# A change to a kernel

A Trainium2 kernel in raw Bass. Each change is traced through the code before it is run; then its result is given, and at the end why.

## The inputs

From the reference program:

~~~python
kernel_name = 'mk_macaron_d1_jaxref_r4_03c174'
~~~

The reference program's inputs, by name, type and shape:

~~~text
L0_attn_x: float32 [1, 4096, 256]
L0_attn_ln_w: float32 [256]
L0_attn_ln_b: float32 [256]
L0_attn_W_in: float32 [256, 1096]
L0_attn_dt_bias: float32 [8]
L0_attn_A_log: float32 [8]
L0_attn_D: float32 [8]
L0_attn_rms_w: float32 [512]
L0_attn_W_out: float32 [512, 256]
L0_ffn_wqkv: float32 [2, 256, 1536]
L0_ffn_q_scale: float32 [2, 64]
L0_ffn_k_scale: float32 [2, 64]
L0_ffn_wo: float32 [2, 512, 256]
L0_ffn_ln_g: float32 [2, 256]
L0_ffn_ln_b: float32 [2, 256]
L0_ffn_w1: float32 [2, 256, 1364]
L0_ffn_b1: float32 [2, 1364]
L0_ffn_w2: float32 [2, 682, 256]
L0_ffn_b2: float32 [2, 256]
~~~

## The kernel

This version passes the check below. Parts that the changes do not touch are left out, as marked.

~~~python
import numpy as np
import concourse.bass as bass
from concourse import mybir
from contextlib import ExitStack
F32 = mybir.dt.float32
F32R = mybir.dt.float32r
BF16 = mybir.dt.bfloat16
ALU = mybir.AluOpType
ACT = mybir.ActivationFunctionType
AX = mybir.AxisListType
P = 128
N = 4096
DIM = 256
KT = DIM // P
HEADS, HD = 8, 64
INNER = HEADS * HD
OT = INNER // P
HID = 682
HC = -(-HID // P)
HTAIL = HID - (HC - 1) * P
LAYERS = 2
DOWN_LAG = 5
QW = 4
QUAD = QW * P
QUADS = N // QUAD
TRIPS = LAYERS * QUADS
REGION = (QUADS + 1) * QUAD
QK_SCALE = 8.0
MASKED = -1.0e30
START = 1
# ... lines 31 to 44 left out
FAC = 0
B2 = FAC + 4 * HD
LG, LB = B2 + DIM, B2 + DIM + KT
B1A = LB + KT
B1G = B1A + HC
SMALL = B1G + HC
# ... lines 51 to 53 left out
def region_row(g):
    return (g + (g >> 3) + 1) * QUAD
def macaron_program(nc, t, blocks=(0, 1), mamba=True):
    ctx = ExitStack()
    with ctx:
# ... lines 59 to 62 left out
        def sem(name):
            return ctx.enter_context(nc.semaphore(name))
        ident = sb("ident", [P, P])
        mask_first = sb("mask_first", [P, 2 * P])
        mask_rest = sb("mask_rest", [P, 2 * P])
        halfpow = sb("halfpow", [P, 16])
        eps = sb("eps", [P, 2, QW])
        gap = sb("gap", [P, 1])
        half = sb("half", [P, 1])
        zrow = sb("zrow", [1, DIM])
        small_raw = sb("small_raw", [P, LAYERS, SMALL])
# ... lines 74 to 82 left out
        u_in = sb("u_in", [P, QW, DIM])
# ... lines 84 to 105 left out
        x1 = sb("x1", [P, QW, DIM])
        x1s = sb("x1s", [P, 2, 2, P])
        stats = sb("stats", [P, 2, 2, 6])
# ... lines 109 to 121 left out
        xres = sb("xres", [P, 2, 2, DIM])
        x2 = sb("x2", [P, 2, 2, DIM])
        ln_mv = sb("ln_mv", [P, QW, 2])
        ln_v = sb("ln_v", [P, QW])
        ln_r = sb("ln_r", [P, QW])
        QK = ps("QK", 1024)
        VB = ps("VB", 512)
        SC = [ps("SC0", 512), ps("SC1", 512)]
        TP = [ps("TP0", 512), ps("TP1", 512)]
# ... lines 131 to 134 left out
        tri, after, ones = u_shift[:, 0, :], u_shift[:, 1, :], u_shift[:, 2, :]
        mp = small[:, 0:MSMALL]
        mh, mhf = hT[0], hTf[0]
        xln = x1
        hm = x2[:].rearrange("p a t c -> p (a t) c")
# ... lines 140 to 158 left out
        tiny = pT_flat[:, 1, 3 * P:4 * P]
        (v_, av_, e_, d_, r_, s_, s2_, p_, dt_, dth_, a_) = [tiny[:, k * NH:(k + 1) * NH] for k in range(11)]
# ... lines 161 to 166 stand in the diff
        names = """sp_steps const_loaded const_done zero_stored small_done u_loaded0 u_loaded1 u_loaded2 u_loaded3
            rope_loaded0 rope_loaded1 rope_loaded2 rope_loaded3 raw_qkv raw_o raw_1 raw_2
# ... lines 169 to 171 left out
            k_sum nmraw_done negmax exp_done ptA ptD v_sb rinv_done o_norm
# ... lines 173 to 179 stand in the diff
            m_yd m_upd m_t2 m_t3 m_y2 m_sq m_rv m_rms m_yn m_stmp m_state m_yT_psum m_yT_hi m_yT m_mo m_out m_out_stored
            m_u0""".split()
        S = {}
        for nme in names:
            S[nme] = sem(nme)
        mix = (mamba and len(blocks) == 2) or blocks == ()
        LN0 = QUADS if blocks else 0
        block = ctx.enter_context(nc.Block())
        x_in, x_out = t["x_in"], t["x_out"]
        U = t["u_dram"]
        def start_counts(engine, part):
            for nme in names[part::5]:
                engine.sem_inc(S[nme], START)
        def rows(T, row, count=P):
            return T[bass.ds(row, count), :]
        def rowtiles(T, row, tiles, c0=0, c1=DIM):
            return T[bass.ds(row, tiles * P), c0:c1].rearrange("(t p) c -> p t c", p=P)
# ... lines 197 to 230 stand in the diff
                sp.dma_start(wqkv_raw[:], t["wqkv"][l].rearrange("(k p) n -> p k n", p=P)).then_inc(S["raw_qkv"], 16)
                sp.dma_start(wo_raw[:], t["wo"][l].rearrange("(k p) n -> p k n", p=P)).then_inc(S["raw_o"], 16)
                for k in range(KT):
                    sp.dma_start(w1_raw[:, k, :, 0:HID], t["w1"][l, k * P:(k + 1) * P, :].rearrange("p (s n) -> p s n", s=2)).then_inc(S["raw_1"], 16)
                sp.dma_start(w2_raw[:, 0:HC - 1, :], t["w2"][l, 0:(HC - 1) * P, :].rearrange("(k p) n -> p k n", p=P)).then_inc(S["raw_2"], 16)
                sp.dma_start(w2_raw[0:HTAIL, HC - 1, :], t["w2"][l, (HC - 1) * P:HID, :]).then_inc(S["raw_2"], 16)
            def load_window(b, g, j):
                row = region_row(g) + j * P
                sp.dma_start(u_in[:, j, :], rows(U, row)).then_inc(S[f"u_loaded{j}"], 16)
                sp.dma_start(u_shift[:, j, :], U[bass.ds(row - 1, P), P:DIM]).then_inc(S[f"u_loaded{j}"], 16)
                sp.dma_start(rope_raw[:, j].rearrange("p a b c -> p (a b c)"),
                             t["rope"][bass.ds((g & 7) * QUAD + j * P, P), :]).then_inc(S[f"rope_loaded{j}"], 16)
            def shift_x1(i, h):
                done = S[f"x1s_loaded{h}"]
                sp.dma_start(x1s[1:P, h], x1[0:P - 1, 2 * h:2 * h + 2, P:DIM]).then_inc(done, 16)
                if h:
                    sp.dma_start(x1s[0:1, h], x1[P - 1:P, 1:3, P:DIM]).then_inc(done, 16)
                else:
                    sp.dma_start(x1s[0:1, h, 1], x1[P - 1:P, 0, P:DIM]).then_inc(done, 16)
                    with sp.If((i & (QUADS - 1)) == 0):
                        sp.dma_start(x1s[0:1, h, 0], zrow[0:1, 0:P]).then_inc(done, 16)
                    with sp.Else():
                        sp.dma_start(x1s[0:1, h, 0], x1[P - 1:P, QW - 1, P:DIM]).then_inc(done, 16)
            def stack(b):
# ... lines 255 to 273 stand in the diff
                    load_window(b, 0, j)
                for name, per in (("wqkv_ready", 1), ("rest_ready", 3)):
                    sp.wait_ge(S[name], START + (2 * b + 1) * per)
                load_weights(1)
                with sp.Fori(0, TRIPS) as i:
                    tokens = (i & (QUADS - 1)) * QUAD
                    for j in range(QW):
# ... lines 281 to 284 left out
                        sp.wait_ge(S[f"u_stored{j // 2}"], START + 16 * (base + i + 2))
                        settle()
                        sp.wait_ge(S["fold_done"], START + 65 * b + 4 * i + j + 1)
                        settle()
                        load_window(b, i + 1, j)
                        if j % 2:
# ... lines 291 to 297 stand in the diff
                        sp.wait_ge(S[f"u_stored{h}"], START + 16 * (base + 8 + i))
                        settle()
                        sp.dma_start(rowtiles(U, region_row(i) + REGION + h * 2 * P, 2), x2[:, h]).then_inc(S[f"u_stored{h}"], 16)
                        sp.wait_ge(S[f"out_done{h}"], START + 16 * b + i + 1)
                        sp.dma_start(rowtiles(x_out[b], tokens + h * 2 * P, 2), xres[:, h]).then_inc(S[f"out_stored{h}"], 16)
                for h in range(2):
                    sp.wait_ge(S[f"out_stored{h}"], START + 16 * (16 * b + 16))
                    sp.wait_ge(S[f"u_stored{h}"], START + 16 * (base + 24))
            def state_space():
                src = t["m_in"]
# ... lines 308 to 342 left out
                    sp.dma_start(rowtiles(t["m_out"], q * QUAD, QW), xsum).then_inc(S["m_out_stored"], 16)
# ... lines 344 to 361 left out
        def _(pe):
# ... lines 363 to 416 left out
            def attention(b, i, j):
# ... lines 418 to 434 left out
                def weigh(hp):
# ... lines 436 to 444 left out
                    for hh, h in enumerate(pair_heads(hp)):
                        for s in range(2):
                            slot = (0, QW - 1)[s] if j == 0 else j - 1 + s
# ... lines 448 to 492 left out
            def feed_forward(b, i):
                w3 = 64 * b + 4 * i + 3
                ring = [SC[0], SC[1], TP[1]]
                for h in range(2):
# ... lines 497 to 532 left out
                    for c in range(HC):
                        ins = down(1, c)
                    ins.then_inc(S["w2_out"], 1)
            def state_space():
# ... lines 537 to 543 stand in the diff
                        ins = split_product(out, [a[:, k, 0:P] for a in mh], [a[:, k, c0:c0 + n] for a in w_in],
                                            k == 0, k == KT - 1)
# ... lines 546 to 549 left out
                def transpose_bc(x, s):
# ... lines 551 to 554 left out
                    nc.tensor.transpose(TP[1][0:D_STATE, P:2 * P], bcr[s][:, D_STATE:2 * D_STATE], ident[:]).then_inc(S["m_bcT_psum"], 1)
                def sums(x):
                    pe.wait_ge(S["m_bcT"], START + x + 1)
                    nc.tensor.matmul(TP[1][:, 2 * P:3 * P], bcT[:, 0:P], bcT[:, P:2 * P], start=True, stop=True)
                    pe.wait_ge(S["m_a"], START + x + 1)
                    for n, left in enumerate((tri, after, ones)):
                        ins = nc.tensor.matmul(TP[1][:, 3 * P + n * NH:3 * P + (n + 1) * NH], left, a_, start=True, stop=True)
# ... lines 562 to 568 stand in the diff
                def transpose_y(m):
                    pe.wait_ge(S["m_yn"], START + m + 1)
                    for c in range(OT):
                        ins = nc.tensor.transpose(TP[0][:, c * P:(c + 1) * P],
# ... lines 573 to 583 left out
                in_project(QK[:, INNER:2 * INNER], INNER, INNER, "m_x_proj")
# ... lines 585 to 592 stand in the diff
                        x = m + 1
# ... lines 594 to 597 left out
                        pe.wait_ge(S["m_out"], START + (m if j == 0 else m - 1))
                        if j:
# ... lines 600 to 605 stand in the diff
                        pe.wait_ge(S["m_MT"], START + m + 1)
# ... lines 607 to 615 left out
                        pe.wait_ge(S["m_t1"], START + m + 1)
# ... lines 617 to 626 stand in the diff
            for b in blocks:
# ... lines 628 to 630 left out
            if not blocks:
                state_space()
# ... lines 633 to 638 stand in the diff
            def hi_qkv(n):
# ... lines 640 to 644 left out
            def xT_high(x):
                act.wait_ge(S["xT_psum"], START + x + 1)
                nc.scalar.activation(xT[0][:], TP[0][:, 0:DIM], ACT.Copy).then_inc(S["xT_hi"], 1)
# ... lines 648 to 701 left out
            def feed_forward(b, i):
                for h in range(2):
# ... lines 704 to 706 left out
                    for c in range(HC):
# ... lines 708 to 712 left out
                        nc.scalar.activation(gl[:, c % 2, :], (SC[0], SC[1], TP[1])[c % 3][:, 0:2 * P], ACT.Gelu,
                                             bias=small[:, B1G + c:B1G + c + 1]).then_inc(S["gelu_done"], 1)
                    if h == 0:
                        hidden_in(f + 1, hTf[1], TP[0])
# ... lines 717 to 722 stand in the diff
                v_out(65 * b, 0)
                qT_out(65 * b)
                with act.Fori(0, TRIPS) as i:
# ... lines 726 to 735 left out
            def state_space():
                A = nc.scalar.activation
                act.wait_ge(S["m_par"], START + 16 * 11)
                A(w_in[0], w_in_raw, ACT.Copy)
                for c in range(OT):
                    A(w_out[0][:, c, :], w_out_raw[:, c, :], ACT.Copy, scale=small[:, RMSW + c:RMSW + c + 1])
                A(small[:, NEGA:NEGA + NH], small[:, NEGA:NEGA + NH], ACT.Exp).then_inc(S["m_par_done"], 1)
# ... lines 743 to 749 stand in the diff
                    act.wait_ge(S["m_b_proj"], START + x + 1)
                    A(tbc, VB[:, 0:2 * D_STATE], ACT.Tanh, scale=0.5).then_inc(S["m_tbc"], 1)
                    act.wait_ge(S["m_v"], START + x + 1)
                    A(av_, v_, ACT.Abs).then_inc(S["m_abs"], 1)
                    act.wait_ge(S["m_abs"], START + x + 1)
                    A(e_, av_, ACT.Exp, scale=-1.0).then_inc(S["m_e"], 1)
                def gates_xz(x):
                    act.wait_ge(S["m_x_proj"], START + x + 1)
                    A(sq[:, INNER:2 * INNER], QK[:, INNER:2 * INNER], ACT.Tanh, scale=0.5).then_inc(S["m_tx"], 1)
                    act.wait_ge(S["m_z_proj"], START + x + 1)
                    A(sq[:, 0:INNER], QK[:, 0:INNER], ACT.Tanh, scale=0.5).then_inc(S["m_tz"], 1)
                def yT_high(m):
                    act.wait_ge(S["m_yT_psum"], START + m + 1)
                    A(oT[0][:].rearrange("p c t -> p (c t)"), TP[0][:], ACT.Copy).then_inc(S["m_yT_hi"], 1)
                def decays(x, s):
                    act.wait_ge(S["m_misc"], START + x + 1)
                    A(ex[s], TP[1][:, 3 * P:3 * P + 3 * NH], ACT.Exp).then_inc(S["m_ex"], 1)
                    act.wait_ge(S["m_MT"], START + x)
                    act.wait_ge(S["m_d"], START + x + 1)
                    for n in range(2):
                        ins = A(decay[:, n * 4 * P:(n + 1) * 4 * P], SC[n][:], ACT.Exp)
                    ins.then_inc(S["m_L"], 1)
# ... lines 772 to 779 stand in the diff
                        x = m + 1
                        gates_bcdt(x)
# ... lines 782 to 794 stand in the diff
                    state_space()
            if not blocks:
                state_space()
        @block.vector
        def _(dve):
            V_ = nc.vector
            start_counts(dve, 3)
            def split_lo(raw, pair, hi_done, n, done):
                dve.wait_ge(S[hi_done], START + n)
                V_.tensor_tensor(pair[1], raw, pair[0].bitcast(F32), ALU.subtract).then_inc(S[done], 1)
# ... lines 805 to 813 left out
            def rope_products(x, xs, part, done):
# ... lines 815 to 820 left out
                src = QK[:, part * INNER:(part + 1) * INNER].rearrange("p (h d) -> p h d", d=HD)
# ... lines 822 to 910 left out
            def norm_stats(f, loaded, h):
                dve.wait_ge(S[f"x1s_loaded{h}"], START + loaded)
                for tt in range(2):
                    V_.bn_stats(stats[:, tt, 0, :], x1[:, 2 * h + tt, 0:P])
                    ins = V_.bn_stats(stats[:, tt, 1, :], x1s[:, h, tt, :])
                ins.then_inc(S["stats_done"], 1)
                dve.wait_ge(S["stats_done"], START + f + 1)
                V_.memset(gap[:], 0.0)
                for tt in range(2):
                    ins = V_.bn_aggr(mv[:, tt, :], stats[:, tt].rearrange("p a s -> p (a s)"))
                ins.then_inc(S["mv_done"], 1)
            def normalise(f, h):
                dve.wait_ge(S["rstd_done"], START + f + 1)
                for tt in range(2):
                    for k, src in ((0, x1[:, 2 * h + tt, 0:P]), (1, x1s[:, h, tt, :])):
                        ins = V_.tensor_scalar(hn[h][:, tt, k * P:(k + 1) * P], src, mv[:, tt, 0:1], rstd[:, tt:tt + 1],
                                               ALU.subtract, ALU.mult)
                ins.then_inc(S["hn_done"], 1)
# ... lines 929 to 933 left out
            def feed_forward(b, i):
                w3 = 64 * b + 4 * i + 3
                for h in range(2):
# ... lines 937 to 939 left out
                    for c in range(HC):
# ... lines 941 to 945 left out
                        V_.scalar_tensor_tensor(gf[:, c % 2, :], (SC[0], SC[1], TP[1])[c % 3][:, 2 * P:4 * P],
                                                small[:, B1A + c:B1A + c + 1], gl[:, c % 2, :],
                                                ALU.add, ALU.mult).then_inc(S["gf_done"], 1)
                        dve.wait_ge(S["gf_done"], START + 6 * f + c + 1)
                        V_.tensor_copy(gg[0][:, c, :], gf[:, c % 2, :]).then_inc(S["gg_hi"], 1)
                        if c == HC - 1:
                            dve.wait_ge(S["gg_hi"], START + 6 * f + 6)
                            dve.wait_ge(S["gg_ready"], START + 6 * f + 5)
                            V_.tensor_tensor(gg[1][:, c, :], gf[:, c % 2, :], gg[0][:, c, :].bitcast(F32),
                                             ALU.subtract).then_inc(S["gg_ready"], 1)
# ... lines 956 to 959 left out
                    if h == 0:
                        normalise(f + 1, 1)
                        hidden_split(f + 1, 1)
                    dve.wait_ge(S["w2_out"], START + f + 1)
# ... lines 964 to 990 stand in the diff
                xT_low(65 * b)
# ... lines 992 to 998 left out
                with dve.Fori(0, TRIPS) as i:
                    for j in range(QW):
                        if j == QW - 1:
                            with dve.If(i == QUADS - 1):
                                lo_qkv(2 * b + 2)
                                dve.wait_ge(S["fold_done"], START + 65 * b + 32)
                                V_.tensor_copy(small[:, FAC:B2], small_raw[:, 1, FAC:B2]).then_inc(S["small_done"], 1)
# ... lines 1006 to 1010 left out
            def state_space():
                T = V_.tensor_tensor
                def heads(a):
                    return a.unsqueeze(2).to_broadcast([a.shape[0], NH, HD])
# ... lines 1015 to 1042 stand in the diff
                    dve.wait_ge(S["m_hT_hi"], START + x + 1)
                    T(mh[1][:, :, 0:P], mhf[:, :, 0:P], mh[0][:, :, 0:P].bitcast(F32), ALU.subtract).then_inc(S["m_hT"], 1)
                STEPS = LOG1P_TERMS + 8
                def gates_bcdt(x, slot, tabs):
# ... lines 1047 to 1050 left out
                    V_.scalar_tensor_tensor(bc2, tbc, 1.0, VB[:, 0:2 * D_STATE], ALU.add, ALU.mult).then_inc(S["m_v"], 1)
# ... lines 1052 to 1103 left out
                def cb_out(x):
                    dve.wait_ge(S["m_ex"], START + x + 1)
                    dve.wait_ge(S["m_MT"], START + x)
                    T(scT, TP[1][:, 2 * P:3 * P], tri, ALU.mult).then_inc(S["m_scT"], 1)
                def weights(x):
                    dve.wait_ge(S["m_L"], START + x + 1)
                    dve.wait_ge(S["m_scT"], START + x + 1)
                    T(mT.rearrange("p (h l) -> p h l", h=NH), decay.rearrange("p (h l) -> p h l", h=NH),
                      scT.unsqueeze(1).to_broadcast([P, NH, P]), ALU.mult).then_inc(S["m_MT"], 1)
# ... lines 1113 to 1116 left out
                T(w_in[1], w_in_raw, w_in[0].bitcast(F32), ALU.subtract)
                for c in range(OT):
                    ins = V_.scalar_tensor_tensor(w_out[1][:, c, :], w_out_raw[:, c, :], small[:, RMSW + c:RMSW + c + 1],
# ... lines 1120 to 1135 stand in the diff
                        x = m + 1
                        gates_bcdt(x, (j + 1) % QW, q + (2 if j == QW - 1 else 1))
# ... lines 1138 to 1141 left out
                        dve.wait_ge(S["m_yd"], START + m + 1)
                        dve.wait_ge(S["m_t1"], START + m + 1)
# ... lines 1144 to 1149 stand in the diff
                        cb_out(x)
                        gate_z(x)
                        dve.wait_ge(S["m_stmp"], START + m + 1)
                        dve.wait_ge(S["m_upd"], START + m + 1)
                        T(state, s_tmp, OB[0:D_STATE, :], ALU.add).then_inc(S["m_state"], 1)
                        if j:
# ... lines 1156 to 1169 stand in the diff
                            dve.wait_ge(S["m_out"], START + 4 * q + 4)
                            for tt in range(QW):
                                ins = V_.bn_stats(stats[:, tt // 2, tt % 2, :], xsum[:, tt, :])
                            ins.then_inc(S["ln_stats"], 1)
                            dve.wait_ge(S["ln_stats"], START + LN0 + q + 1)
# ... lines 1175 to 1177 left out
                            ins.then_inc(S["ln_mv"], 1)
                            dve.wait_ge(S["ln_rstd"], START + LN0 + q + 1)
                            for h in range(2):
                                dve.wait_ge(S[f"u_stored{h}"], START + 16 * (24 * len(blocks[:1]) + q))
# ... lines 1182 to 1191 left out
            V_.memset(eps[:, 0, :], EPS_LN)
            V_.memset(eps[:, 1, :], EPS_SSM)
            for l in range(LAYERS):
# ... lines 1195 to 1200 stand in the diff
                V_.tensor_scalar(small_raw[:, l, FAC + HD:FAC + HD + HD // 2], small_raw[:, l, FAC + HD:FAC + HD + HD // 2], -QK_SCALE, None, ALU.mult)
                V_.tensor_scalar(small_raw[:, l, FAC + HD + HD // 2:FAC + 2 * HD], small_raw[:, l, FAC + HD + HD // 2:FAC + 2 * HD], QK_SCALE, None, ALU.mult)
                ins = V_.tensor_scalar(small_raw[:, l, FAC + 3 * HD:FAC + 3 * HD + HD // 2], small_raw[:, l, FAC + 3 * HD:FAC + 3 * HD + HD // 2], -1.0, None, ALU.mult)
            ins.then_inc(S["const_done"], 2)
            dve.wait_ge(S["const_done"], START + 3)
# ... lines 1206 to 1212 left out
        def _(pool):
            G = nc.gpsimd
# ... lines 1215 to 1248 left out
            def feed_forward(b, i):
                add_bias(b, i, 0)
                for h in range(2):
                    f = 2 * (16 * b + i) + h
                    for c in range(HC - 1):
                        pool.wait_ge(S["gg_hi"], START + 6 * f + c + 1)
                        G.tensor_tensor(gg[1][:, c, :], gf[:, c % 2, :], gg[0][:, c, :].bitcast(F32), ALU.subtract).then_inc(S["gg_ready"], 1)
# ... lines 1256 to 1261 left out
                    G.tensor_tensor(hn_tile[:], flat, half[:].to_broadcast([P, 2 * DIM]), ALU.mult).then_inc(S["x2_half"], 1)
                    pool.wait_ge(S["x2_half"], START + f + 1)
# ... lines 1264 to 1279 stand in the diff
                        nj = (j + 1) % QW
# ... lines 1281 to 1286 left out
            def state_space():
# ... lines 1288 to 1290 left out
                def root(n, which, mv_n):
                    pool.wait_ge(S["m_mv"], START + mv_n)
                    T(mvar[:, which], mmv[:, which, :, 1], eps[:, which, :], ALU.add).then_inc(S["m_var"], 1)
                    pool.wait_ge(S["m_var"], START + mv_n)
                    T(mrs[:, which], mvar[:, which], halfpow[:, 0:QW], ALU.pow).then_inc(S["m_rstd"], 1)
# ... lines 1296 to 1316 left out
                with pool.Fori(0, QUADS) as q:
                    for j in range(QW):
                        m = 4 * q + j
                        pool.wait_ge(S["m_state"], START + m + 1)
                        T(s_tmp.rearrange("p (h d) -> p h d", h=NH), state.rearrange("p (h d) -> p h d", h=NH),
                          ex[j % 2][0:D_STATE, 2 * NH:3 * NH].unsqueeze(2).to_broadcast([D_STATE, NH, HD]), ALU.mult).then_inc(S["m_stmp"], 1)
                        a_masked(m + 1)
                        pool.wait_ge(S["m_t2"], START + m + 1)
# ... lines 1325 to 1335 stand in the diff
                    T(ln_r[:], ln_v[:], halfpow[:, 0:QW], ALU.pow).then_inc(S["ln_rstd"], 1)
# ... lines 1337 to 1342 stand in the diff
                if b == 0 and mix:
                    state_space()
            if not blocks:
# ... lines 1346 to 1370 left out
def build(nc, arrays, blocks=(0, 1)):
# ... lines 1372 to 1374 left out
    t["u_dram"] = nc.dram_tensor("u_dram", ((LAYERS + 2) * REGION, DIM), F32, kind="Internal").ap()
# ... lines 1376 to 1405 left out
~~~

## The check

Each version is built for the chip and then run in the instruction-level simulator with its race detector on. The run must end, and the outputs must be finite and agree with the reference within bounds. A version can fail by a data race, a semaphore race, a deadlock, NaN or inf, wrong values, a read of memory that it has not written, or a refusal by the build. The simulator fills memory that was never written with NaN and refuses most reads of bytes that still belong to an earlier tile.

## Change 1, to the kernel above

~~~diff
--- before.py
+++ after.py
@@ -161,6 +161,8 @@
         ex = [probs_flat[:, 0, k * 3 * NH:(k + 1) * 3 * NH] for k in range(2)]
         ssum, rms, rmsh = [tiny[:, 14 * NH + k:14 * NH + k + 1] for k in range(3)]
         s_tmp = probs_flat[0:D_STATE, 1]
+        ln_in = [x1[:], x2[:].rearrange("p a t c -> p (a t) c")]
+        ln_out = [u_in[:], xres[:].rearrange("p a t c -> p (a t) c")]
         mmv = sb("mmv", [P, 2, QW, 2])
         mvar = sb("mvar", [P, 2, QW])
         mrs = sb("mrs", [P, 2, QW])
@@ -173,7 +175,7 @@
             x1s_loaded0 x1s_loaded1
             stats_done mv_done var_done rstd_done hn_done hT_psum hT_f hT_hi hT_ready ga_psum gelu_done gf_done gg_hi gg_ready
             w2_out x2_half x1b_done x2_done xres_loaded0 xres_loaded1 out_done0 out_done1 u_stored0 u_stored1 out_stored0 out_stored1
-            ln_loaded ln_stats ln_mv ln_var ln_rstd ln_done
+            ln_loaded0 ln_loaded1 ln_stats ln_done ln_mv ln_var ln_rstd
             m_par m_par_done m_loaded m_tab m_stats m_mv m_var m_rstd m_xln m_hn m_xsum
             m_hT_psum m_hTf m_hT_hi m_hT m_b_proj m_x_proj m_z_proj m_tbc m_bmul m_bc m_v m_abs m_e m_dchain m_a
             m_tx m_tz m_x2h m_z2h m_atri m_bcT_psum m_bcT m_misc m_ex m_scT m_d m_L m_yo m_t1 m_MT m_xc m_xcd m_dx
@@ -197,34 +199,6 @@
         @block.sync
         def _(sp):
             start_counts(sp, 0)
-            for dst, src in ((ident[:], t["ident"]), (mask_first[:, 0:P], t["mask"][:, P:2 * P]), (mask_rest[:], t["mask"])):
-                sp.dma_start(dst, src).then_inc(S["const_loaded"], 16)
-            for l in range(LAYERS):
-                sm = small_raw[:, l, :]
-                for g, w in ((0, t["q_scale"]), (1, t["k_scale"])):
-                    for cs in range(2):
-                        o = FAC + (2 * g + cs) * HD
-                        if cs == 0:
-                            parts = ((0, 0, HD),)
-                        else:
-                            parts = ((0, HD // 2, HD // 2), (HD // 2, 0, HD // 2))
-                        for d0, s0, n in parts:
-                            sp.dma_start(sm[:, o + d0:o + d0 + n], w[l:l + 1, s0:s0 + n].to_broadcast([P, n])).then_inc(S["const_loaded"], 16)
-                sp.dma_start(sm[:, B2:B2 + DIM], t["b2"][l:l + 1, :].to_broadcast([P, DIM])).then_inc(S["const_loaded"], 16)
-                with nc.allow_non_contiguous_dma("parameters laid along partitions, once"):
-                    for o, w in ((LG, t["ln_g"]), (LB, t["ln_b"])):
-                        sp.dma_start(sm[:, o:o + KT], w[l, :].rearrange("(k p) -> p k", p=P)).then_inc(S["const_loaded"], 16)
-                    for o, h in ((B1A, 0), (B1G, HID)):
-                        sp.dma_start(sm[:, o:o + HC - 1], t["b1"][l, h:h + (HC - 1) * P].rearrange("(k p) -> p k", p=P)).then_inc(S["const_loaded"], 16)
-            sp.wait_ge(S["const_done"], START + 1)
-            with nc.allow_non_contiguous_dma("parameters laid along partitions, once"):
-                for l in range(LAYERS):
-                    for o, h in ((B1A, 0), (B1G, HID)):
-                        sp.dma_start(small_raw[0:HTAIL, l, o + HC - 1:o + HC],
-                                     t["b1"][l, h + (HC - 1) * P:h + HID].rearrange("(p k) -> p k", k=1)).then_inc(S["const_loaded"], 16)
-            for r in range(LAYERS + 1):
-                sp.dma_start(U[r * REGION + QUAD - 1:r * REGION + QUAD, :], zrow[:]).then_inc(S["zero_stored"], 16)
-            sp.wait_ge(S["zero_stored"], START + 16 * (LAYERS + 1))
             def settle():
                 sp.sem_inc(S["sp_steps"])
             def load_weights(l):
@@ -255,19 +229,26 @@
                 if b:
                     for name, per in (("wqkv_ready", 1), ("rest_ready", 3)):
                         sp.wait_ge(S[name], START + 2 * b * per)
-                load_weights(0)
-                src = x_in[b]
                 base = 24 * b
                 if b == 0:
-                    with sp.Fori(0, QUADS) as g:
-                        sp.wait_ge(S["ln_done"], START + 4 * g)
-                        settle()
-                        sp.dma_start(x1[:], rowtiles(src, g * QUAD, QW)).then_inc(S["ln_loaded"], 16)
-                        sp.wait_ge(S["ln_done"], START + 4 * g + 4)
-                        settle()
-                        for h in range(2):
-                            sp.wait_ge(S[f"u_stored{h}"], START + 16 * g)
-                            sp.dma_start(rowtiles(U, region_row(g) + h * 2 * P, 2), u_in[:, 2 * h:2 * h + 2, :]).then_inc(S[f"u_stored{h}"], 16)
+                    def load_quad(s, row):
+                        sp.dma_start(ln_in[s], rowtiles(x_in[0], row, QW)).then_inc(S[f"ln_loaded{s}"], 16)
+                    for s in range(2):
+                        load_quad(s, s * QUAD)
+                    sp.wait_ge(S["const_done"], START + 1)
+                load_weights(0)
+                if b == 0:
+                    with sp.Fori(0, QUADS // 2) as n:
+                        for s in range(2):
+                            sp.wait_ge(S["ln_done"], START + 2 * n + s + 1)
+                            settle()
+                            for h in range(2):
+                                sp.dma_start(rowtiles(U, (2 * n + s + 1) * QUAD + h * 2 * P, 2),
+                                             ln_out[s][:, 2 * h:2 * h + 2, :]).then_inc(S[f"u_stored{h}"], 16)
+                            load_quad(s, ((2 * n + 2 + s) & (QUADS - 1)) * QUAD)
+                    for s in range(2):
+                        sp.wait_ge(S[f"ln_loaded{s}"], START + 16 * (QUADS // 2 + 1))
+                    sp.wait_ge(S["zero_stored"], START + 16 * (LAYERS + 1))
                 for h in range(2):
                     sp.wait_ge(S[f"u_stored{h}"], START + 16 * (base + QUADS))
                 for j in range(QW):
@@ -291,7 +272,7 @@
                             h = j // 2
                             sp.wait_ge(S[f"out_stored{h}"], START + 16 * (16 * b + i))
                             settle()
-                            sp.dma_start(xres[:, h], rowtiles(src, tokens + h * 2 * P, 2)).then_inc(S[f"xres_loaded{h}"], 16)
+                            sp.dma_start(xres[:, h], rowtiles(x_in[b], tokens + h * 2 * P, 2)).then_inc(S[f"xres_loaded{h}"], 16)
                     for h in range(2):
                         f = 2 * (16 * b + i) + h
                         sp.wait_ge(S["x2_done"], START + f + 1)
@@ -537,7 +518,7 @@
                 def transpose_h(slot, quad):
                     pe.wait_ge(S["m_hn"], START + quad)
                     for k in range(KT):
-                        ins = nc.tensor.transpose(TP[0][:, k * P:(k + 1) * P], hm[:, slot, k * P:(k + 1) * P], ident[:])
+                        ins = nc.tensor.transpose(SC[0][:, k * P:(k + 1) * P], hm[:, slot, k * P:(k + 1) * P], ident[:])
                     ins.then_inc(S["m_hT_psum"], 1)
                 def in_project(out, c0, n, done):
                     for k in range(KT):
@@ -562,7 +543,7 @@
                     ins.then_inc(S["m_misc"], 1)
                 def segment_sums(x):
                     pe.wait_ge(S["m_atri"], START + x + 1)
-                    pe.wait_ge(S["m_L"], START + x)
+                    pe.wait_ge(S["m_hTf"], START + x + 2)
                     for n in range(2):
                         ins = nc.tensor.matmul(SC[n][:], after, a_tri[:, n * 4 * P:(n + 1) * 4 * P], start=True, stop=True)
                     ins.then_inc(S["m_d"], 1)
@@ -585,8 +566,8 @@
                 in_project(QK[:, 0:INNER], 0, INNER, "m_z_proj")
                 transpose_bc(0, 0)
                 sums(0)
+                transpose_h(1, 1)
                 segment_sums(0)
-                transpose_h(1, 1)
                 with pe.Fori(0, QUADS) as q:
                     for j in range(QW):
                         m = 4 * q + j
@@ -600,6 +581,8 @@
                             transpose_y(m - 1)
                         pe.wait_ge(S["m_z2h"], START + x)
                         in_project(QK[:, 0:INNER], 0, INNER, "m_z_proj")
+                        pe.wait_ge(S["m_L"], START + x)
+                        transpose_h((j + 2) % QW, q + (2 if j >= QW - 2 else 1))
                         pe.wait_ge(S["m_state"], START + m + 1)
                         nc.tensor.matmul(OB[:], bcT[:, P:2 * P], state, start=True, stop=True).then_inc(S["m_yo"], 1)
                         pe.wait_ge(S["m_v"], START + x + 1)
@@ -617,10 +600,8 @@
                         pe.wait_ge(S["m_xcd"], START + m + 1)
                         nc.tensor.matmul(OB[0:D_STATE, :], bcr[j % 2][:, 0:D_STATE], xcd, start=True, stop=True).then_inc(S["m_upd"], 1)
                         segment_sums(x)
-                        pe.wait_ge(S["m_out"], START + m)
-                        transpose_h((j + 2) % QW, q + (2 if j >= QW - 2 else 1))
                         if j == QW - 1:
-                            pe.wait_ge(S["m_hTf"], START + m + 3)
+                            pe.wait_ge(S["m_out"], START + m)
                             transpose_y(m)
                             out_project(m)
             pe.wait_ge(S["const_done"], START + 3)
@@ -633,6 +614,34 @@
         @block.scalar
         def _(act):
             start_counts(act, 2)
+            def load_constants():
+                for dst, src in ((ident[:], t["ident"]), (mask_first[:, 0:P], t["mask"][:, P:2 * P]), (mask_rest[:], t["mask"])):
+                    act.dma_start(dst, src).then_inc(S["const_loaded"], 16)
+                for l in range(LAYERS):
+                    sm = small_raw[:, l, :]
+                    for g, w in ((0, t["q_scale"]), (1, t["k_scale"])):
+                        for cs in range(2):
+                            o = FAC + (2 * g + cs) * HD
+                            if cs == 0:
+                                parts = ((0, 0, HD),)
+                            else:
+                                parts = ((0, HD // 2, HD // 2), (HD // 2, 0, HD // 2))
+                            for d0, s0, n in parts:
+                                act.dma_start(sm[:, o + d0:o + d0 + n], w[l:l + 1, s0:s0 + n].to_broadcast([P, n])).then_inc(S["const_loaded"], 16)
+                    act.dma_start(sm[:, B2:B2 + DIM], t["b2"][l:l + 1, :].to_broadcast([P, DIM])).then_inc(S["const_loaded"], 16)
+                    with nc.allow_non_contiguous_dma("parameters laid along partitions, once"):
+                        for o, w in ((LG, t["ln_g"]), (LB, t["ln_b"])):
+                            act.dma_start(sm[:, o:o + KT], w[l, :].rearrange("(k p) -> p k", p=P)).then_inc(S["const_loaded"], 16)
+                        for o, h in ((B1A, 0), (B1G, HID)):
+                            act.dma_start(sm[:, o:o + HC - 1], t["b1"][l, h:h + (HC - 1) * P].rearrange("(k p) -> p k", p=P)).then_inc(S["const_loaded"], 16)
+                act.wait_ge(S["const_done"], START + 1)
+                with nc.allow_non_contiguous_dma("parameters laid along partitions, once"):
+                    for l in range(LAYERS):
+                        for o, h in ((B1A, 0), (B1G, HID)):
+                            act.dma_start(small_raw[0:HTAIL, l, o + HC - 1:o + HC],
+                                         t["b1"][l, h + (HC - 1) * P:h + HID].rearrange("(p k) -> p k", k=1)).then_inc(S["const_loaded"], 16)
+                for r in range(LAYERS + 1):
+                    act.dma_start(U[r * REGION + QUAD - 1:r * REGION + QUAD, :], zrow[:]).then_inc(S["zero_stored"], 16)
             def split_hi(raw, hi, loaded, count, done):
                 act.wait_ge(S[loaded], START + count)
                 nc.scalar.activation(hi, raw, ACT.Copy).then_inc(S[done], 1)
@@ -717,6 +726,7 @@
             def stack(b):
                 hi_qkv(2 * b + 1)
                 hi_rest(2 * b + 1)
+                act.wait_ge(S["const_done"], START + 3)
                 xT_high(65 * b)
                 squares_k(65 * b)
                 squares_q(65 * b)
@@ -743,7 +753,7 @@
                 def h_out(x):
                     act.wait_ge(S["m_hT_psum"], START + x + 1)
                     for k in range(KT):
-                        ins = A(mhf[:, k, 0:P], TP[0][:, k * P:(k + 1) * P], ACT.Identity,
+                        ins = A(mhf[:, k, 0:P], SC[0][:, k * P:(k + 1) * P], ACT.Identity,
                                 bias=small[:, LNBM + k:LNBM + k + 1], scale=small[:, LNW + k:LNW + k + 1])
                     ins.then_inc(S["m_hTf"], 1)
                 def gates_bcdt(x):
@@ -772,8 +782,8 @@
                 h_out(0)
                 gates_bcdt(0)
                 gates_xz(0)
+                h_out(1)
                 decays(0, 0)
-                h_out(1)
                 with act.Fori(0, QUADS) as q:
                     for j in range(QW):
                         m = 4 * q + j
@@ -782,13 +792,13 @@
                         if j:
                             yT_high(m - 1)
                         gates_xz(x)
+                        h_out(m + 2)
                         act.wait_ge(S["m_y2"], START + m + 1)
                         A(ysq[:], y2, ACT.Square, accum_out=ssum).then_inc(S["m_sq"], 1)
                         decays(x, (j + 1) % 2)
-                        h_out(m + 2)
                         if j == QW - 1:
                             yT_high(m)
-            act.wait_ge(S["const_done"], START + 3)
+            load_constants()
             for b in blocks:
                 stack(b)
                 if b == 0 and mix:
@@ -964,27 +974,28 @@
                     dve.wait_ge(S["x1b_done"], START + f + 1)
                     x2h_ = x2[:, h].rearrange("p t c -> p (t c)")
                     V_.tensor_tensor(x2h_, OB[:], x2h_, ALU.add).then_inc(S["x2_done"], 1)
-            def input_norm(b):
-                with dve.Fori(0, QUADS) as g:
-                    n = 8 * b + g
-                    dve.wait_ge(S["ln_loaded"], START + 16 * (n + 1))
-                    for tt in range(QW):
-                        ins = V_.bn_stats(stats[:, tt // 2, tt % 2, :], x1[:, tt, :])
-                    ins.then_inc(S["ln_stats"], 1)
-                    dve.wait_ge(S["ln_stats"], START + n + 1)
-                    V_.memset(gap[:], 0.0)
-                    for tt in range(QW):
-                        ins = V_.bn_aggr(ln_mv[:, tt, :], stats[:, tt // 2, tt % 2, :])
-                    ins.then_inc(S["ln_mv"], 1)
-                    dve.wait_ge(S["ln_rstd"], START + n + 1)
+            def input_norm():
+                with dve.Fori(0, QUADS // 2) as n:
+                    for s in range(2):
+                        dve.wait_ge(S[f"ln_loaded{s}"], START + 16 * (n + 1))
+                        dve.wait_ge(S["ln_mv"], START + 2 * n + s)
+                        for tt in range(QW):
+                            ins = V_.bn_stats(stats[:, tt // 2, tt % 2, :], ln_in[s][:, tt, :])
+                        ins.then_inc(S["ln_stats"], 1)
+                        dve.wait_ge(S["ln_stats"], START + 2 * n + s + 1)
+                        V_.memset(gap[:], 0.0)
+                        for tt in range(QW):
+                            ins = V_.bn_aggr(mmv[:, s, tt, :], stats[:, tt // 2, tt % 2, :])
+                        ins.then_inc(S["ln_mv"], 1)
                     for h in range(2):
-                        dve.wait_ge(S[f"u_stored{h}"], START + 16 * g)
-                    for tt in range(QW):
-                        V_.tensor_scalar(u_in[:, tt, :], x1[:, tt, :], ln_mv[:, tt, 0:1], ln_r[:, tt:tt + 1],
-                                         ALU.subtract, ALU.mult).then_inc(S["ln_done"], 1)
+                        dve.wait_ge(S[f"u_stored{h}"], START + 32 * n)
+                    for s in range(2):
+                        dve.wait_ge(S["ln_rstd"], START + 2 * n + s + 1)
+                        for tt in range(QW):
+                            ins = V_.tensor_scalar(ln_out[s][:, tt, :], ln_in[s][:, tt, :], mmv[:, s, tt, 0:1], mrs[:, s, tt:tt + 1],
+                                                   ALU.subtract, ALU.mult)
+                        ins.then_inc(S["ln_done"], 1)
             def stack(b):
-                if b == 0:
-                    input_norm(b)
                 V_.tensor_copy(small[:], small_raw[:, 0, :]).then_inc(S["small_done"], 1)
                 lo_qkv(2 * b + 1)
                 lo_rest(2 * b + 1)
@@ -1015,28 +1026,32 @@
                 def chain(ins, n):
                     ins.then_inc(S["m_dchain"], 1)
                     dve.wait_ge(S["m_dchain"], START + n)
-                def norm_stats(n, src, stat, mv_done, which, first, second):
+                def norm_stats(n, src, which):
                     for tt in range(QW):
                         ins = V_.bn_stats(stats[:, tt // 2, tt % 2, :], src[:, tt, :])
-                    ins.then_inc(S[stat], 1)
-                    dve.wait_ge(S[stat], START + first)
+                    ins.then_inc(S["m_stats"], 1)
+                    dve.wait_ge(S["m_stats"], START + n)
                     V_.memset(gap[:], 0.0)
                     for tt in range(QW):
                         ins = V_.bn_aggr(mmv[:, which, tt, :], stats[:, tt // 2, tt % 2, :])
-                    ins.then_inc(S[mv_done], 1)
-                    dve.wait_ge(S[second], START + n)
+                    ins.then_inc(S["m_mv"], 1)
                 def normalise(dst, src, which, done):
                     for tt in range(QW):
                         ins = V_.tensor_scalar(dst[:, tt, :], src[:, tt, :], mmv[:, which, tt, 0:1], mrs[:, which, tt:tt + 1],
                                                ALU.subtract, ALU.mult)
                     ins.then_inc(S[done], 1)
-                def norms(g):
+                def input_stats(g):
                     dve.wait_ge(S["m_loaded"], START + 16 * (g + 1))
-                    norm_stats(2 * g + 1, u_in, "m_stats", "m_mv", 0, 2 * g + 1, "m_rstd")
+                    norm_stats(2 * g + 1, u_in, 0)
+                def first_norm(g):
+                    dve.wait_ge(S["m_rstd"], START + 2 * g + 1)
                     dve.wait_ge(S["m_xsum"], START + g)
                     normalise(xln, u_in, 0, "m_xln")
                     dve.wait_ge(S["m_xln"], START + g + 1)
-                    norm_stats(2 * g + 2, xln, "m_stats", "m_mv", 1, 2 * g + 2, "m_rstd")
+                    norm_stats(2 * g + 2, xln, 1)
+                def second_norm(g):
+                    dve.wait_ge(S["m_rstd"], START + 2 * g + 2)
+                    normalise(hm, xln, 1, "m_hn")
                 def h_split(x):
                     dve.wait_ge(S["m_hTf"], START + x + 1)
                     V_.tensor_copy(mh[0][:, :, 0:P], mhf[:, :, 0:P]).then_inc(S["m_hT_hi"], 1)
@@ -1120,16 +1135,17 @@
                                                   w_out[0][:, c, :].bitcast(F32), ALU.mult, ALU.subtract)
                 ins.then_inc(S["m_par_done"], 1)
                 dve.wait_ge(S["m_par_done"], START + 2)
-                norms(0)
-                normalise(hm, xln, 1, "m_hn")
+                input_stats(0)
+                first_norm(0)
+                second_norm(0)
                 h_split(0)
                 gates_bcdt(0, 0, 1)
                 bcT_out(0)
                 gate_x(0)
                 gate_z(0)
                 cb_out(0)
+                h_split(1)
                 weights(0)
-                h_split(1)
                 with dve.Fori(0, QUADS) as q:
                     for j in range(QW):
                         m = 4 * q + j
@@ -1144,6 +1160,9 @@
                         T(ysum, ysum, VB[:].rearrange("p (h d) -> p h d", h=NH), ALU.add).then_inc(S["m_t2"], 1)
                         bcT_out(x)
                         gate_x(x)
+                        h_split(m + 2)
+                        if j == 1:
+                            first_norm(q + 1)
                         dve.wait_ge(S["m_t3"], START + m + 1)
                         dve.wait_ge(S["m_yn"], START + m)
                         T(y2, ysum, z2h, ALU.mult).then_inc(S["m_y2"], 1)
@@ -1156,14 +1175,13 @@
                             output(m - 1, j - 1)
                         dve.wait_ge(S["m_sq"], START + m + 1)
                         V_.tensor_scalar(rms, ssum, 1.0 / INNER, 4 * EPS_SSM, ALU.mult, ALU.add).then_inc(S["m_rv"], 1)
-                        if j == 2:
-                            dve.wait_ge(S["m_hT_psum"], START + m + 2)
-                            normalise(hm, xln, 1, "m_hn")
                         weights(x)
                         y_norm(m)
-                        h_split(m + 2)
+                        if j == 0:
+                            input_stats(q + 1)
                         if j == 1:
-                            norms(q + 1)
+                            dve.wait_ge(S["m_hT_psum"], START + m + 3)
+                            second_norm(q + 1)
                         if j == QW - 1:
                             yT_low(m)
                             output(m, j)
@@ -1195,6 +1213,8 @@
                 for o in (B1A, B1G):
                     ins = V_.memset(small_raw[:, l, o + HC - 1:o + HC], 0.0)
             ins.then_inc(S["const_done"], 1)
+            if 0 in blocks:
+                input_norm()
             dve.wait_ge(S["const_loaded"], START + 16 * (3 + LAYERS * (6 + 1 + 2 + 2 + 2)))
             for l in range(LAYERS):
                 V_.tensor_scalar(small_raw[:, l, FAC:FAC + HD], small_raw[:, l, FAC:FAC + HD], QK_SCALE, None, ALU.mult)
@@ -1264,16 +1284,14 @@
                     pool.wait_ge(S[f"xres_loaded{h}"], START + 16 * (16 * b + i + 1))
                     res = xres[:, h].rearrange("p t c -> p (t c)")
                     G.tensor_tensor(res, hn_tile[:], res, ALU.add).then_inc(S[f"out_done{h}"], 1)
-            def input_norm(b):
-                with pool.Fori(0, QUADS) as g:
-                    n = 8 * b + g
-                    pool.wait_ge(S["ln_mv"], START + n + 1)
-                    G.tensor_tensor(ln_v[:], ln_mv[:, :, 1], eps[:, 0, :], ALU.add).then_inc(S["ln_var"], 1)
-                    pool.wait_ge(S["ln_var"], START + n + 1)
-                    G.tensor_tensor(ln_r[:], ln_v[:], halfpow[:, 0:4], ALU.pow).then_inc(S["ln_rstd"], 1)
+            def input_norm():
+                with pool.Fori(0, QUADS // 2) as n:
+                    for s in range(2):
+                        pool.wait_ge(S["ln_mv"], START + 2 * n + s + 1)
+                        G.tensor_tensor(mvar[:, s], mmv[:, s, :, 1], eps[:, 0, :], ALU.add).then_inc(S["ln_var"], 1)
+                        pool.wait_ge(S["ln_var"], START + 2 * n + s + 1)
+                        G.tensor_tensor(mrs[:, s], mvar[:, s], halfpow[:, 0:4], ALU.pow).then_inc(S["ln_rstd"], 1)
             def stack(b):
-                if b == 0:
-                    input_norm(b)
                 rope_window(b, 65 * b, 0, 0, 17 * b + 1, 2 * b + 1)
                 with pool.Fori(0, TRIPS) as i:
                     for j in range(QW):
@@ -1325,11 +1343,12 @@
                         pool.wait_ge(S["m_dx"], START + m + 1)
                         T(ysum, ysum, dx, ALU.add).then_inc(S["m_t3"], 1)
                         inputs(m + 1, (j + 1) % 2)
+                        if j == 1:
+                            root(q + 1, 1, 2 * q + 4)
                         pool.wait_ge(S["m_rv"], START + m + 1)
                         T(rmsh, rms, halfpow[:, 0:1], ALU.pow).then_inc(S["m_rms"], 1)
-                        if j == 1:
+                        if j == 0:
                             root(q + 1, 0, 2 * q + 3)
-                            root(q + 1, 1, 2 * q + 4)
                     pool.wait_ge(S["ln_mv"], START + LN0 + q + 1)
                     G.tensor_tensor(ln_v[:], ln_mv[:, :, 1], eps[:, 0, :], ALU.add).then_inc(S["ln_var"], 1)
                     pool.wait_ge(S["ln_var"], START + LN0 + q + 1)
@@ -1337,6 +1356,9 @@
                     pool.wait_ge(S["m_u0"], START + q + 1)
                     pool.wait_ge(S["m_out_stored"], START + 16 * (q + 1))
                     sum_input()
+            pool.wait_ge(S["const_done"], START + 1)
+            if 0 in blocks:
+                input_norm()
             pool.wait_ge(S["const_done"], START + 3)
             for b in blocks:
                 stack(b)
~~~

### Trace

1. Hunks, in order.
 - Aliases `ln_in` (x1, x2) and `ln_out` (u_in, xres).
 - `ln_loaded` splits into `ln_loaded0/1`.
 - SP loses the constant and zero-row DMAs. It gains early `load_quad`, a 4-trip loop over two slots, and waits on `ln_loaded{s}` and `zero_stored`.
 - `src` becomes `x_in[b]`.
 - PE: `transpose_h` writes SC[0] instead of TP[0]. `segment_sums` waits on `m_hTf`, and `transpose_h` moves before the `m_yo` matmul. The last-j waits change.
 - ACT: gains `load_constants`, and `const_done` START+3 moves behind the weight splits. `h_out` reads SC[0] and moves before `m_y2`.
 - DVE: `input_norm` uses `mmv`/`mrs` and runs before the constants. `norms` splits into three calls; `h_split` moves.
 - Pool: `input_norm` uses `mvar`/`mrs` and runs after `const_done` START+1. The two `root` calls move.

2. Constant counts. ACT issues 3 DMAs, then per layer 6 scale pieces, 1 b2, 2 ln, 2 b1 and 2 tails. That matches `16 * (3 + LAYERS * (6 + 1 + 2 + 2 + 2))`. Tails and zero rows follow `act.wait_ge(S["const_done"], START + 1)`, so the DVE memset of column HC-1 comes first. `zero_stored` gets 48, and SP waits START+48 before the first window, so the row at `row - 1` is written by then. Closed.

3. Startup cycle? DVE signals `const_done` 1, runs `input_norm`, then waits on `const_loaded`. Pool enters on START+1, SP's first loads wait on nothing, and ACT's loads need only START+1. `load_weights(0)` comes behind SP's wait for `const_done` START+1. ACT's `hi_qkv`/`hi_rest` come before START+3 and need SP's raw loads only; their bodies are partly left out. Printed waits form no cycle.

4. eps and halfpow at START+1. The eps memsets precede the instruction that gives `const_done` its first 1, on DVE. Halfpow's writer is in left-out lines; the printed lines do not contradict it.

5. `input_norm`, n=0. Loads give `ln_loaded0` and `ln_loaded1` 16 each, and DVE waits START+16. For s=0 the `ln_mv` wait is START+0; for s=1 it is START+1, so `bn_aggr` of s=0 is complete before `stats` is rewritten. Pool writes `mvar[:, s]`, waits `ln_var` START+s+1, then writes `mrs[:, s]`. DVE waits `ln_rstd` START+s+1 before reading mmv and mrs, which also settles its own `bn_aggr`. The last of four `tensor_scalar`s increments `ln_done`, one per quad.

6. SP at n=0: after `ln_done` START+1 it stores u_in as two halves to row 512 and loads quad 2 into x1. After START+2 it stores xres to row 1024 and loads quad 3. `region_row(g)` for g<8 is (g+1)*512, the same rows. The x1 reload follows the last read of x1. At n=1 DVE waits `u_stored{h}` START+32 before rewriting both outputs.

7. Two DMAs share `u_stored{h}`. Can a partial count satisfy a wait? The Trainium skill's DMA page warns that a second DMA's early increments can fill the first one's count. Here DVE waits for 32*n when exactly 32*n have been issued, since iteration n's stores need its `ln_done`. SP's next wait is 16*8, the full total. No wait sits between. On `ln_loaded{s}` only one load is in flight at a time.

8. Last trip n=3: `(8 + s) & 7` gives quads 0 and 1, two surplus loads into x1 and x2. Each semaphore reaches 16*5, and SP waits `QUADS // 2 + 1` = 5 before any window load. Later writers of x1 and x2 depend on `u_loaded`, issued after this. The xres load follows the `u_stored` wait of 16*8, so the store reading xres is done.

9. mmv reuse at n=1: DVE's new `bn_aggr` follows its own reads and its `ln_rstd` wait, which follows pool's read. Pool's new mrs write waits for the new `ln_mv`, behind DVE's normalise in a FIFO queue. `ln_stats`, `ln_mv`, `ln_var` and `ln_rstd` all end at 8 = LN0, as the state-space waits need. `ln_done` now ends at 8 rather than 32; no printed state-space line waits on it.

10. SC[0] shared by `transpose_h` and `segment_sums`. Prologue: transpose 0, `h_out(0)`, transpose 1, then `segment_sums(0)` waits `m_hTf` START+2, so `h_out(1)` has read SC[0]. Loop m=0, x=1: before transpose 2, PE waits `m_L` START+1, so `decays(0)` has read SC[0] and SC[1]. `segment_sums(1)` waits START+3, which is `h_out(2)`. Middle m=17: `m_L` 18 and `m_hTf` 20, which `h_out(19)` supplies. Last m=31: `m_L` 32, `m_hTf` 34 from `h_out(33)`. The dropped `m_L` wait is implied by the earlier one on the same PE stream.

11. First SC[0] write after block 0: PE waits on `m_hn`, which follows DVE's `m_par_done` START+2. That includes ACT's increment, behind ACT's stack. Closed by that wait.

12. TP[0]: the removed `m_out` wait guarded `transpose_h` there. `transpose_y(m)` at j=3 keeps `m_out` START+m, and the next iteration's start keeps START+m-1 (or m at j=0). The old `m_hTf` guard has no subject now, because `h_out` no longer reads TP[0].

13. mhf and mh: `h_out(m+2)` follows `gates_xz(x)`, which waits for x and z projections of x; these needed `h_split(x)`. So mhf has been read, and mh has been consumed by PE before `h_split(m+2)` writes it, since that waits `m_hTf` m+3.

14. Deadlock in the loop? At m, PE's transpose needs `m_L` m+1 and `m_z2h` m+1, both from iteration m-1. `h_split(m+2)` sits after `gate_x(x)` and before `m_t3`; ACT reaches `h_out` before `m_y2`. `segment_sums(x)` needs that `h_out` and `m_atri` START+x+1. `decays(x)` then follows y2. No return edge.

15. Norms: j=0 end, `input_stats(q+1)` gives `m_mv` 2q+3; pool's `root` follows its rms at j=0. At j=1, `first_norm` waits `m_rstd` 2q+3, then gives `m_mv` 2q+4; pool takes it after `inputs`, before `m_rv`. DVE reaches `first_norm` without needing `m_t3` of that m, and pool's `m_t3` comes before `root`. `second_norm` waits 2q+4 at the end of j=1.

16. hm overwrite: at m=4q+1 DVE waits `m_hT_psum` m+3 = 4q+4, all four slots transposed. The next transpose at j=2 waits `m_hn` q+2, given at the end of j=1. xln overwrite waits `m_xsum` q+1, supplied by the pool's end of q-1; `m_out_stored` there depends on finished outputs. SP's load for q+1 is now wanted at the end of j=0; its waits are left out.

17. Weighing: every printed hazard closes. The riskiest new access is the transpose into SC[0], closed by `pe.wait_ge(S["m_L"], START + x)` and `pe.wait_ge(S["m_hTf"], START + x + 2)`. Remaining doubt lies in left-out lines: SP's state-space loads and the initialisers. The forecast is a pass.

Verdict before the run: it passes the check (chance of passing: 84 in 100).

### Result

The version failed with a semaphore race.

~~~text
SemaphoreRace: Pool (I-5733) increments semaphore 191:ln_rstd from 2 to 3 and is not ordered after DVE (I-3861)'s wait for it >= 2, which can be met by PE (I-798) (incremented it to 1) and also by this update: on hardware the wait may pass after either.
~~~

## Trying a fix

The numbers are raw counts, and `START` is 1. The DVE wait for `ln_rstd` >= 2 is `START + 2 * n + s + 1` at n=0, s=0. It should count PE's start increment and Pool's `pow` for s=0; the update from 2 to 3 is Pool's `pow` for s=1. The new DVE loop gives both `ln_mv` increments before its first `ln_rstd` wait, so Pool may finish both roots first. Nothing orders Pool's second increment after PE's start increment, so two Pool increments could meet the wait without it. The old loop gave the next `ln_mv` only behind that wait. Pool needs a wait for the previous `ln_rstd` count before each root; this keeps both quads in flight. `ln_done` has the same form: two DVE increments with no wait on that count between them. Its start engine likely is DVE, by the stride of five, but that rests on left-out lines, so it gets the same guard.

~~~diff
--- before.py
+++ after.py
@@ -992,4 +992,5 @@
                     for s in range(2):
                         dve.wait_ge(S["ln_rstd"], START + 2 * n + s + 1)
+                        dve.wait_ge(S["ln_done"], START + 2 * n + s)
                         for tt in range(QW):
                             ins = V_.tensor_scalar(ln_out[s][:, tt, :], ln_in[s][:, tt, :], mmv[:, s, tt, 0:1], mrs[:, s, tt:tt + 1],
@@ -1291,4 +1292,5 @@
                         G.tensor_tensor(mvar[:, s], mmv[:, s, :, 1], eps[:, 0, :], ALU.add).then_inc(S["ln_var"], 1)
                         pool.wait_ge(S["ln_var"], START + 2 * n + s + 1)
+                        pool.wait_ge(S["ln_rstd"], START + 2 * n + s)
                         G.tensor_tensor(mrs[:, s], mvar[:, s], halfpow[:, 0:4], ALU.pow).then_inc(S["ln_rstd"], 1)
             def stack(b):
~~~

Each root now follows a wait that needs the start increment and every earlier root, so the increment from 2 to 3 comes after everything the DVE wait counted. The `ln_done` guard does the same for SP's waits. Both new waits ask only for counts already due from the start engine and the waiting engine's own earlier work, so they add no cycle and change no total. The main risk is a second fault in the moved state-space steps or in left-out lines. Chance of passing: 82 in 100.

The patched version passed the check.

The run confirms that the patched order satisfies the check; the patched version was not run on a chip. It cures the fault: Pool cannot raise `ln_rstd` again before the start count and its own earlier increments are in. Both `ln_mv` increments still come first, so no part of the change is lost. Pool may wait there for a late PE. The `ln_done` guard was not run alone and rests on a guess at left-out lines. If DVE does give that start count, DVE's second increment already comes after both increments that SP's wait counts, so the guard would not be needed.

## Why change 1 failed

By the check's rule, an increment that a wait did not count is safe when ordered after that wait, or after the increments it counted. Before the change each trip raised `ln_mv` once and then waited for `ln_rstd`, so Pool's next increment followed the wait.

For this pair only the checker objects: either way of reaching the count includes Pool's first increment, so `mrs[:, 0]` is written. No chip run shows this.

The trace in hindsight. Step 5 left the gap. What it says of the data holds, but it closed "DVE waits `ln_rstd` START+s+1" by treating START as already present, and no step visited `start_counts`. Step 1 reported only that `ln_loaded` splits; it missed that the same line moves `ln_rstd` two places along the list, which changes the engine that gives its offset. Step 9 checked reuse and the final counts, again with the offset assumed.

The printed `for nme in names[part::5]:` deals the offsets to five engines, and no printed line makes them wait for one another there. Set beside the removed one-quad loop, that line shows the lost protection.

Step 7 asked whether a partial count could meet a wait, but only for DMA semaphores. Step 17's claim that every printed hazard closes is therefore false. The 29 constant DMAs of step 2 and the eight increments of `ln_rstd` in step 9 hold.

To carry over. When a change lets a producer run two increments ahead of a wait, check that the later increment is ordered after the wait, or after every increment that the wait counts, an initial offset from a third engine included.
